# A change to a kernel

A Trainium2 kernel in raw Bass. Each change is traced through the code before it is run; then its result is given, and at the end why.

## The inputs

From the reference program:

~~~python
kernel_name = 'mk_adj_resnorm_d2_adj_r2_ad8b26'
_drawn_inputs = setup_inputs
def setup_inputs(seed: int=0):
    np.random.seed(seed)
    _w = jnp.asarray
    def _rec_inputs():
        import jax
        import jax.numpy as jnp
        _gk = jax.random.key(seed)
        x = -9.806e-05 + 1 * jax.random.normal(jax.random.fold_in(_gk, 1), (4096, 64), jnp.float32)
        _a = jax.random.bernoulli(jax.random.fold_in(_gk, 2), 0.000976562, (4096, 4096))
        _a = jnp.logical_or(_a, jnp.swapaxes(_a, -1, -2))
        _a = jnp.logical_or(_a, jnp.eye(4096, dtype=bool))
        adj = _a.astype(jnp.int32)
        return (x, adj)
    x, adj = _rec_inputs()
    def _L0_gnn_setup():
        import jax, jax.numpy as jnp
        import numpy as np
        ALPHA = 0.2
        NEG_BIG = -9000000000000000.0
        key = jax.random.key(seed)
        k1, k2, k3, k4, k5 = jax.random.split(key, 5)
        N, M, F_in, F_out = (4096, 4096, 64, 64)
        item_embs = jax.random.normal(k1, (N, F_in), dtype=jnp.float32)
        entity_embs = jax.random.normal(k2, (M, F_in), dtype=jnp.float32)
        adj = jax.random.randint(k3, (N, M), 0, 2, dtype=jnp.int32)
        W = jax.random.normal(k4, (F_in, F_out), dtype=jnp.float32)
        a = jax.random.normal(k5, (2 * F_out, 1), dtype=jnp.float32)
        return {'item_embs': item_embs, 'entity_embs': entity_embs, 'adj': adj, 'W': W, 'a': a}
    _L0_gnn_all = _L0_gnn_setup()
    _L0_gnn_in = {k: v for k, v in _L0_gnn_all.items() if k in ('entity_embs', 'W', 'a')}
    del _L0_gnn_all
    def _L1_gnn_setup():
        import jax, jax.numpy as jnp
        import numpy as np
        N = 6144
        IN_C = 64
        OUT_C = 64
        NEG_INF = -1000000000.0
        key = jax.random.key(seed)
        k1, k2, k3, k4 = jax.random.split(key, 4)
        x = jax.random.normal(k1, (N, IN_C), dtype=jnp.float32)
        edge_index = jax.random.randint(k2, (N, N), 0, 2, dtype=jnp.int32)
        weight_w = jax.random.normal(k3, (IN_C, OUT_C), dtype=jnp.float32) * (1.0 / np.sqrt(IN_C))
        weight_a = jax.random.normal(k4, (2 * OUT_C, 1), dtype=jnp.float32) * (1.0 / np.sqrt(OUT_C))
        bias = jnp.zeros((OUT_C,), dtype=jnp.float32)
        return {'x': x, 'edge_index': edge_index, 'weight_w': weight_w, 'weight_a': weight_a, 'bias': bias}
    _L1_gnn_all = _L1_gnn_setup()
    _L1_gnn_in = {k: v for k, v in _L1_gnn_all.items() if k in ('weight_w', 'weight_a', 'bias')}
    del _L1_gnn_all
    return {'x': x, 'adj': adj, 'L0_gnn_entity_embs': _L0_gnn_in['entity_embs'], 'L0_gnn_W': _L0_gnn_in['W'], 'L0_gnn_a': _L0_gnn_in['a'], 'L1_gnn_weight_w': _L1_gnn_in['weight_w'], 'L1_gnn_weight_a': _L1_gnn_in['weight_a'], 'L1_gnn_bias': _L1_gnn_in['bias']}
def setup_inputs(seed=0):
    import zlib
    import numpy as np
    out = dict(_drawn_inputs(seed))
    spreads = {'L1_gnn_bias': (0.0, 0.1)}
    factors = {}
    for name, (base, spread) in spreads.items():
        noise = np.random.default_rng([zlib.crc32(name.encode()), seed]).standard_normal(out[name].shape)
        drawn = base * np.exp(spread * noise) if base else spread * noise
        out[name] = jnp.asarray(drawn.astype(out[name].dtype))
    for name, factor in factors.items():
        out[name] = (out[name] * factor).astype(out[name].dtype)
    return out
~~~

## The kernel

This version passes the check below. Parts that the changes do not touch are left out, as marked.

~~~python
from contextlib import ExitStack
import concourse.bass as bass
from concourse import mybir
F32 = mybir.dt.float32
BF16 = mybir.dt.bfloat16
FP8 = mybir.dt.float8e4
I8 = mybir.dt.int8
I32 = mybir.dt.int32
ALU = mybir.AluOpType
ACT = mybir.ActivationFunctionType
AX = mybir.AxisListType
P = 128
ALPHAS = (0.2, 0.01)
LN_EPS = 1e-5
ONE_AS_INT8, HALF_AS_INT8 = 56.0, 48.0
MASK_MARGIN = 60.0
WIDTHS = ((4, 8, 8, 8, 4), (4, 8, 8, 8, 4))
SEEDS = ((29, 28, 28, 16, 26), (26, 18, 18, 10, 0))
def build(nc, x, adj, E, W0, a0, W1, a1, bias, out):
    N, F = x.shape
    F1 = F + 1
    G = 32
    JT = N // P
    chunks = [(l, sum(w[:c]), w[c]) for l, w in enumerate(WIDTHS) for c in range(len(w))]
    NCH = len(chunks)
    NC = len(WIDTHS[0])
    assert all(sum(w) == JT for w in WIDTHS)
    RT = max(max(w) for w in WIDTHS)
    CW = RT * P
    HALF = N // 2
    Q = 4
    QW = N // 2
    BY_ACT = (slice(0, 4), slice(4, 12, 2), slice(20, 28, 4))
    ACT_TILES = {rt for tiles in BY_ACT for rt in range(JT)[tiles]}
    AHEAD = 2 * (WIDTHS[0][0] + 1)
    SEED_AHEAD, NARROW_SEED_AHEAD = 2, 5
    LAG, NARROW_LAG = 2, 4
    SETUP_AT = 2
    SAVE_ACC, PROJECT, SAVE_O, TOTALS_W = 1, 3, 4, 5
    AFTER_WIDE = dict(reciprocal=7, elu=10, sums=13, squares=17, scores=22, rows=25)
    IN_LAST = dict(reciprocal=6, elu=9, sums=13, squares=17, scores=21, rows=23)
    IN_FIRST = dict(reciprocal=6, elu=8, sums=10, squares=13, scores=15, rows=17, maxima=19, second=21)
    IN_LAYER_1 = dict(reciprocal=7, sums=13, squares=18)
    BEHIND_FIRST = 2
    EARLY = (4, 5, 7, 8, 9, 10, 11, 12, 14, 15, 18, 19, 22, 24)
    GT = 4
    PB = 3
    ZB = 3
    AB = 3
    BANK = 512
    FIRSTS = (0, NC)
    LAST = NCH - 1
    KNOWN = JT - WIDTHS[0][-1]
    PART = WIDTHS[1][0]
    assert 2 * PART <= RT and PART // 2 * P <= 512 and max(w[0] for w in WIDTHS[1:]) == PART
    SPREAD = (NC - 2, NC - 1)
    u_scr = nc.dram_tensor("u_row_scratch", [N], BF16, kind="Internal").ap()
    s_scr = nc.dram_tensor("S_rows_scratch", [2, N], F32, kind="Internal").ap()
    with ExitStack() as ctx:
        def sb(name, shape, dt=F32):
            return ctx.enter_context(nc.sbuf_tensor(name, shape, dt))
        def sem(name):
            return ctx.enter_context(nc.semaphore(name))
        v = sb("v", [P, JT, N], FP8)
        v_bytes = v[:, :, :].bitcast(I8)
        adj_in = sb("adj_in", [P, AB, HALF], I32)
        u_row = sb("u_row", [P, N], BF16)
        S_row = sb("S_row", [P, 2, CW])
        PH = CW // 2 + 1
        Pm = sb("Pm", [P, 2 * PB * PH])
        VE = sb("VE", [P, JT, F])
        X = sb("X", [P, JT, F1])
        junk = sb("junk", [P, 2, QW], I8)
        D = sb("D", [P, 2, RT, P], BF16)
        identf = sb("identf", [P, P])
        identb = sb("identb", [P, P], BF16)
        o = sb("o", [P, RT, F1])
        tAB = sb("tAB", [P, RT * (F1 + F)])
        tA = tAB[:, 0:RT * F1].rearrange("p (r f) -> p r f", f=F1)
        tB = tAB[:, RT * F1:].rearrange("p (r f) -> p r f", f=F)
        acc_sums = tAB[:, 0:CW // 2]
        acc_dens = tAB[:, CW // 2:CW // 2 + 2 * P]
        wbc = sb("wbc", [P, 4, F])
        W1p = sb("W1p", [P, 2 * F1])
        W1_first = sb("W1_first", [P, F])
        pick = sb("pick", [P, 4])
        ones = sb("ones", [P, G])
        onesb = sb("onesb", [P, P], BF16)
        totW = sb("totW", [P, F1])
        t_col = sb("t_col", [P, JT])
        s_col = sb("s_col", [P, JT])
        S_col = sb("S_col", [P, 2, JT])
        tau_col = sb("tau_col", [P, 2, JT])
        ntau_col = sb("ntau_col", [P, 2, JT])
        ebias = sb("ebias", [P, 2, 2, JT])
        uS = sb("uS", [P, 2, JT])
        rowsU = sb("rowsU", [JT, P], BF16)
        rowsS = sb("rowsS", [JT, P])
        um = sb("um", [P, 2, RT, Q])
        um_known = sb("um_known", [P, PART])
        g_parts = sb("g_parts", [P, 2, PART], BF16)
        g_least = sb("g_least", [P, PART])
        part_weight = sb("part_weight", [P, 2 * PART])
        um8, T8, a8, A8, g8 = (sb(n, [P, RT]) for n in ("um8", "T8", "a8", "A8", "g8"))
        flag = sb("flag", [P, 2, RT])
        rden, tot1, mean, tot2, var, rstd, mhalf = (
            sb(n, [P, RT]) for n in ("rden", "tot1", "mean", "tot2", "var", "rstd", "mhalf"))
        u_unit = sb("u_unit", [P, JT])
# ... lines 109 to 125 left out
        SUMS = PART // 2 * P + 1
        assert all(w[0] == PART and 2 * w[0] <= RT for w in WIDTHS)
        totrep = tAB[F:2 * F, RT * (F1 + F) - 2 * P:]
        zps = ctx.enter_context(nc.psum_tensor("zps", [P, ZB, CW], F32))
        acc = ctx.enter_context(nc.psum_tensor("acc", [P, 2, BANK], F32))
# ... lines 131 to 146 left out
            sem(n) for n in ("ext_done", "ext_turned", "ext_diag_done", "ext_spread", "ebias_done"))
        uS_ready, uS_turned, rows_saved = sem("uS_ready"), sem("uS_turned"), sem("rows_saved")
        ones_set, totrep_saved = sem("ones_set"), sem("totrep_saved")
        totW_done, totW_saved = sem("totW_done"), sem("totW_saved")
        norm2_done, bound_done = sem("norm2_done"), sem("bound_done")
        parts_done, weights_done = sem("parts_done"), sem("weights_done")
        tanh_done, compared, max_done, D_ready = sem("tanh_done"), sem("compared"), sem("max_done"), sem("D_ready")
        turned, z_done, exp_done, pv_done = sem("turned"), sem("z_done"), sem("exp_done"), sem("pv_done")
        seed_done = sem("seed_done")
        acc_saved, proj_done, o_saved = sem("acc_saved"), sem("proj_done"), sem("o_saved")
        flag_added, rden_done, elu_in = sem("flag_added"), sem("rden_done"), sem("elu_in")
        negative_done, elu_done = sem("negative_done"), sem("elu_done")
        y_done, mean_done, sq_done, var_done = sem("y_done"), sem("mean_done"), sem("sq_done"), sem("var_done")
        rstd_done, new_done = sem("rstd_done"), sem("new_done")
        sprod_done, tprod_done = sem("sprod_done"), sem("tprod_done")
        dve_chain, pool_chain = sem("dve_chain"), sem("pool_chain")
        block = ctx.enter_context(nc.Block())
        def layer(C):
            return chunks[C][0]
        def at(what, C):
            table = IN_FIRST if C == NC else IN_LAYER_1 if layer(C) else IN_LAST if C == NC - 1 else AFTER_WIDE
            return table.get(what)
        def R(C):
            return chunks[C][2]
        def xcols(C):
            return slice(chunks[C][1], chunks[C][1] + chunks[C][2])
        def rows(C):
            return slice(chunks[C][1] * P, (chunks[C][1] + chunks[C][2]) * P)
        def written(event):
            return 32 * min(event, SPREAD[0]) + 16 * max(event - SPREAD[0], 0)
        def segments(C):
            if C == NC:
                first_spread = rows(SPREAD[0]).start
                ends = [0, first_spread // 2, first_spread, KNOWN * P, N]
            elif C == NC + 1:
                ends = [0, QW, KNOWN * P, N]
            else:
                ends = [0, QW, N]
            return [slice(a, b) for a, b in zip(ends, ends[1:])]
        users = []
        for C in range(NCH):
            for J in range(JT):
                if C - 1 in FIRSTS:
                    users += [("totals W", layer(C))] * (J == TOTALS_W)
                if C:
                    users += [("sums", C - 1)] * (J == PROJECT)
                    if J == at("rows", C):
                        users += [("rows", C - 1)] + [("u", C - 1)] * (C - 1 in SPREAD)
                users += [("step", JT * C + J)]
        users += [("sums", LAST)]
        def narrow(C):
            return R(C) * P <= BANK
        def one_bank(user):
            return user[0] == "step" and narrow(user[1] // JT)
        place, users_before = {}, {}
        bank_user, next_bank = [None] * (2 * ZB), 0
        for user in users:
            n = 1 if one_bank(user) else 2
            next_bank += next_bank % n
            banks = [b % (2 * ZB) for b in range(next_bank, next_bank + n)]
            place[user] = banks[0]
            users_before[user] = [u for u in dict.fromkeys(bank_user[b] for b in banks) if u]
            for b in banks:
                bank_user[b] = user
            next_bank += n
        def buf(what, number):
            return place[what, number] // 2
        def mask_of(k):
            b = place["step", k]
            return zps[:, b // 2, b % 2 * BANK:b % 2 * BANK + R(k // JT) * P]
        def wait_buf(eng, what, number):
            for before, m in users_before[what, number]:
                eng.wait_ge({"step": exp_done, "sums": o_saved, "rows": rows_saved,
                             "totals W": totW_saved, "u": u_saved}[before],
                            {"rows": m + 2, "u": JT // GT + m - SPREAD[0] + 1}.get(before, m + 1))
        Pm_at, Pm_step_before = [], []
        half_step, next_half = [-1] * (2 * PB), 0
        for k in range(JT * NCH):
            n = 1 if narrow(k // JT) else 2
            next_half += next_half % n
            halves = [h % (2 * PB) for h in range(next_half, next_half + n)]
            Pm_at.append(halves[0] * PH)
            Pm_step_before.append(max(half_step[h] for h in halves))
            for h in halves:
                half_step[h] = k
            next_half += n
        def Pm_of(k, first, cols):
            return Pm[:, Pm_at[k] + first:Pm_at[k] + first + cols]
        seeded_steps = set()
        for C in range(NCH):
            may = [k for k in range(JT * C, JT * (C + 1)) if users_before["step", k]
                   and all(what == "step" and m >= JT * C for what, m in users_before["step", k])]
            n = min(SEEDS[layer(C)][C - FIRSTS[layer(C)]], len(may))
            seeded_steps |= {k for i, k in enumerate(may) if (i + 1) * n // len(may) > i * n // len(may)}
        def seed_ahead(C):
            return NARROW_SEED_AHEAD if narrow(C) else SEED_AHEAD
        seeds_at = {}
        for k in sorted(seeded_steps):
            seeds_at.setdefault(max(users_before["step", k][-1][1] + 1, k - seed_ahead(k // JT)), []).append(k)
        def seeded(k):
            return k in seeded_steps
        def seeds(k):
            return sum(seeded(i) for i in range(k))
        def wait_v(eng, H):
            by_act = sum(h // 2 in ACT_TILES for h in range(H + 1))
            if H // 2 in ACT_TILES:
                eng.wait_ge(tanh_done, by_act)
            else:
                eng.wait_ge(compared, H + 1 - by_act)
        def wait_S(eng, C):
            if C < 2:
                eng.wait_ge(S_first_landed[C], 16)
            else:
                eng.wait_ge(S_landed[C % 2], 16 * (C // 2))
        def group_tiles(C):
            return 2 if R(C) > 4 else 1
        def diagonals_of(C):
            return C + 1 + (C > NC)
        def flags_of(C):
            return C + 1 + (C >= NC)
        def u_bank(g):
            return zps[:, g // 2 % ZB, g % 2 * BANK:(g % 2 + 1) * BANK]
        def stored(C):
            return 16 * (C - NC + 1)
        def halves_at(C, J):
            if C + 1 >= NC:
                return []
            first, end = max(AHEAD, 2 * chunks[C + 1][1]), 2 * (chunks[C + 1][1] + R(C + 1))
            return [h for h in range(first, end) if (h - first) * 27 // (end - first) == J]
        def pieces_at(C, J):
            nxt = C + 1
            if C == NC - 1:
                early = [(NC, r, q) for q in range(2) for r in range(R(NC))] + [(NC + 1, r, 0) for r in range(R(NC + 1))]
                late = [(NC, r, 2) for r in range(R(NC))]
                return [piece for piece, step in zip(early, EARLY) if step == J] + \
                       [piece for i, piece in enumerate(late) if at("rows", C) + 2 + i == J]
            if C == NC:
                n = R(nxt)
                open_ = [(nxt, r, 0) for r in range(len(EARLY) - 2 * R(NC), n)] + [(nxt, r, 1) for r in range(n)]
                return [piece for i, piece in enumerate(open_) if 1 + i * 18 // len(open_) == J] + \
                       [(NC, r, 3) for r in range(R(NC)) if at("maxima", C) + r // 2 == J] + \
                       [(nxt, r, 2) for r in range(n) if at("second", C) + 1 + r * 7 // n == J]
            if nxt == NCH:
                return []
            n = 2 * R(nxt)
            return [(nxt, i // 2, i % 2) for i in range(n) if i * 29 // n + 1 == J]
        EXT_T, EXT_S = (0, slice(0, 2)), (1, slice(2, 3))
        def ext_places(event):
            n, cols = event
            w = cols.stop - cols.start
            return w, acc[0:w, 0, 0:P], acc[:, 0, 2 * P + 4 * n:2 * P + 4 * n + w]
        def chain(eng, sem_, count):
            def link(ins):
                count[0] += 1
                ins.then_inc(sem_, 1)
                eng.wait_ge(sem_, count[0])
            return link
        @block.sync
        def _(sp):
            def load_half(H):
                if H >= AB:
                    wait_v(sp, H - AB)
                sp.dma_start(adj_in[:, H % AB, :], adj[H // 2 * P:(H // 2 + 1) * P, H % 2 * HALF:(H % 2 + 1) * HALF])\
                    .then_inc(adj_landed[H % AB], 16)
            def load_S(C):
                if C >= 2:
                    sp.wait_ge(z_done, JT * (C - 1) - seeds(JT * (C - 1)))
                    sp.wait_ge(seed_done, seeds(JT * (C - 1)))
                if layer(C):
                    sp.wait_ge(scr_written, written(C - NC + 1))
                sp.dma_start(S_row[:, C % 2, 0:R(C) * P], s_scr[layer(C):layer(C) + 1, rows(C)]
                             .broadcast_to([P, R(C) * P])).then_inc(S_landed[C % 2], 16)
            def store_rows(C):
                sp.wait_ge(rows_saved, C + 2)
                if C not in SPREAD:
                    sp.dma_start(u_scr[rows(C)].rearrange("(n m) -> n m", m=P), rowsU[0:R(C), :])\
                        .then_inc(scr_written, 16)
                sp.dma_start(s_scr[1, rows(C)].rearrange("(n m) -> n m", m=P), rowsS[0:R(C), :])\
                    .then_inc(scr_written, 16)
            def load_u(C):
                sp.dma_start(u_row[:, rows(C)], u_scr[rows(C)].rearrange("(one n) -> one n", one=1)
                             .broadcast_to([P, R(C) * P])).then_inc(u_landed[C], 16)
            def store_out(C):
                sp.wait_ge(new_done, C + 1)
                sp.dma_start(out[rows(C), :].rearrange("(r p) f -> p r f", p=P), tB[:, 0:R(C), :])\
                    .then_inc(out_written, 16)
            sp.dma_start(wraw[:, 0, :], W0).then_inc(w_loaded, 16)
            for k in range(2):
                sp.dma_start(acol[:, k:k + 1], a0[k * F:(k + 1) * F, :]).then_inc(w_loaded, 16)
# ... lines 336 to 362 left out
        def epilogue(eng, ns, link, C, sums=None, squares=None, inverse=None):
# ... lines 364 to 367 left out
            def per_row(t):
                return t.unsqueeze(2).broadcast_to(b3)
            def per_feature(t):
                return t.unsqueeze(1).broadcast_to(b3)
            eng.wait_ge(totW_saved, layer(C) + 1)
            eng.wait_ge(proj_done, C + 1)
            eng.wait_ge(D_ready, flags_of(C))
# ... lines 375 to 387 left out
            if C == 0:
                eng.wait_ge(x_loaded, 16)
            if layer(C) == 0:
                ns.tensor_tensor(tBf, h, xs, ALU.add).then_inc(elu_in, 1)
                eng.wait_ge(negative_done, C + 1)
# ... lines 393 to 395 left out
                ns.tensor_tensor(tBf, tBf, h, ALU.add).then_inc(y_done, 1)
            else:
                ns.tensor_tensor(tBf, h, xs, ALU.add).then_inc(y_done, 1)
            if C == LAST:
# ... lines 400 to 402 left out
            ns.tensor_tensor(tAf, tBf, tBf, ALU.mult).then_inc(sq_done, 1)
            (squares if C == LAST else inverse)(C)
            eng.wait_ge(rstd_done, C + 1)
            ns.tensor_tensor(xs if layer(C) == 0 else tBf, tBf, per_row(rstd[:, 0:n]), ALU.mult).then_inc(new_done, 1)
            if layer(C) == 0 and C not in SPREAD:
                eng.wait_ge(new_done, C + 1)
                ns.tensor_tensor(tAf, xs, per_feature(wbc[:, 2, :]), ALU.mult).then_inc(sprod_done, 1)
                ns.tensor_tensor(tBf, xs, per_feature(wbc[:, 3, :]), ALU.mult).then_inc(tprod_done, 1)
        def reciprocal(C):
            nc.vector.wait_ge(flag_added, C + 1)
            nc.vector.reciprocal(rden[:, 0:R(C)], o[:, 0:R(C), F]).then_inc(rden_done, 1)
        @block.gpsimd
        def _(pool):
# ... lines 416 to 432 left out
            def inverse(C):
                pool.wait_ge(var_done, C + 1)
                g.tensor_tensor(rstd[:, 0:R(C)], var[:, 0:R(C)], mhalf[:, 0:R(C)], ALU.pow).then_inc(rstd_done, 1)
# ... lines 436 to 452 left out
            for C in range(NCH):
# ... lines 454 to 456 left out
                if C == LAST:
                    inverse(C)
                else:
                    epilogue(pool, g, link, C, inverse=inverse)
        @block.scalar
        def _(act):
# ... lines 463 to 473 left out
            def convert(H):
                act.wait_ge(adj_landed[H % AB], 16 * (H // AB + 1))
                a.activation(v[:, H // 2, H % 2 * HALF:(H % 2 + 1) * HALF], adj_in[:, H % AB, :], ACT.Tanh,
                             bias=tanh_bias[:, :], scale=40.0, saturate=False).then_inc(tanh_done, 1)
            def save_rows(C):
                act.wait_ge(uS_turned, C + 2)
                if C:
                    act.wait_ge(scr_written, written(C))
                else:
                    act.wait_ge(S_first_written, 16)
                if C not in SPREAD:
                    a.activation(rowsU[0:R(C), :], zps[0:R(C), buf("rows", C), 0:P], ACT.Copy)
                a.activation(rowsS[0:R(C), :], zps[0:R(C), buf("rows", C), BANK:BANK + P], ACT.Copy)\
                    .then_inc(rows_saved, 1)
            def save_u(g, sl):
                act.wait_ge(uspread_done, g + 1)
                a.activation(u_row[:, sl], u_bank(g)[:, 0:sl.stop - sl.start], ACT.Copy).then_inc(u_saved, 1)
            def save_spread_u(C):
                act.wait_ge(uspread_done, JT // GT + C - SPREAD[0] + 1)
                act.wait_ge(max_done, 2 * JT)
                a.activation(u_row[:, rows(C)], zps[:, buf("u", C), 0:R(C) * P], ACT.Copy).then_inc(u_saved, 1)
            def weigh_parts():
                act.wait_ge(parts_done, 1)
                a.activation(part_weight[:, :], part_weight[:, :], ACT.Exp).then_inc(weights_done, 1)
            def save_totals(l):
                act.wait_ge(acc_saved, FIRSTS[l] + 1)
                for part in range(1 + l):
                    last = a.activation(totrep[:, part * P:(part + 1) * P],
                                        tAB[F:2 * F, (part + 1) * SUMS - 1:(part + 1) * SUMS].broadcast_to([F, P]),
                                        ACT.Copy)
                last.then_inc(totrep_saved, 1)
            def save_totals_W(l):
                act.wait_ge(totW_done, l + 1)
                if l:
                    act.wait_ge(flag_added, NC)
                a.activation(totW[:, 0:F], zps[:, buf("totals W", l), 0:F], ACT.Copy)\
                    .then_inc(totW_saved, 1)
            def save_acc(C):
# ... lines 512 to 517 left out
                if C == NC:
                    a.activation(tAB[:, 0:2 * SUMS].rearrange("p (part i) -> p part i", part=2), acc[:, :, 0:SUMS],
                                 ACT.Copy).then_inc(acc_saved, 1)
                    return
                cols = SUMS if C == 0 else w
                sums = a.activation(acc_sums[:, 0:cols], acc[:, 0, 0:cols], ACT.Copy)
                if layer(C):
                    sums.then_inc(acc_saved, 1)
                    return
# ... lines 527 to 529 left out
            def save_o(C):
# ... lines 531 to 536 left out
                if C == NC:
# ... lines 538 to 543 left out
                    return
                if layer(C):
                    for s in range(2):
                        last = a.activation(o[:, s * h:(s + 1) * h, :], z[:, 0:h * 2 * P]
# ... lines 548 to 556 left out
            def elu_exp(C):
                act.wait_ge(elu_in, C + 1)
                a.activation(tA[:, 0:R(C), 0:F], tB[:, 0:R(C), :], ACT.Relu, scale=-1.0).then_inc(negative_done, 1)
                act.wait_ge(negative_done, C + 1)
                a.activation(o[:, 0:R(C), 0:F], tA[:, 0:R(C), 0:F], ACT.Exp, scale=-1.0).then_inc(elu_done, 1)
# ... lines 562 to 568 left out
            for C in range(NCH):
                act.wait_ge(ebias_done, 3 + 3 * (C >= NC) + 3 * (C > NC))
                wait_S(act, C)
                for J in range(JT):
                    k = JT * C + J
                    if C:
# ... lines 575 to 578 left out
                        if J == at("elu", C):
                            elu_exp(C - 1)
                        if layer(C - 1) == 0 and J == at("rows", C) + 1:
                            save_rows(C - 1)
                            if C - 1 in SPREAD:
                                save_spread_u(C - 1)
                    if C - 1 in FIRSTS and J == PROJECT:
                        save_totals(layer(C))
                    if C - 1 in FIRSTS and J == TOTALS_W + 1:
                        save_totals_W(layer(C))
                    if C == NC and J == KNOWN - seed_ahead(C):
                        act.wait_ge(ebias_done, 9)
                    if C == NC and J == KNOWN:
                        weigh_parts()
                    for H in halves_at(C, J):
                        if H // 2 in ACT_TILES:
                            convert(H)
                    for n in seeds_at.get(k, []):
                        wait_buf(act, "step", n)
                        a.activation(mask_of(n), S_row[:, C % 2, 0:R(C) * P], ACT.Relu,
                                     bias=ntau_col[:, layer(C), n % JT:n % JT + 1]).then_inc(seed_done, 1)
                    if seeded(k):
                        act.wait_ge(turned, k + 1)
                    else:
                        act.wait_ge(z_done, k + 1 - seeds(k))
                    if Pm_step_before[k] >= 0:
                        act.wait_ge(pv_done, Pm_step_before[k] + 1)
                    a.activation(Pm_of(k, 0, R(C) * P), mask_of(k), ACT.Exp,
                                 bias=ebias[:, layer(C), int(seeded(k)), J:J + 1])\
                        .then_inc(exp_done, 1)
            save_acc(LAST)
            save_o(LAST)
        @block.vector
        def _(dve):
# ... lines 613 to 634 left out
            def ext_out(event):
                n, cols = event
                if cols.start == 0:
                    link(d.tensor_reduce(ext[:, 0:1], t_col[:, :], AX.X, ALU.max))
                    link(d.tensor_reduce(ext[:, 1:2], t_col[:, :], AX.X, ALU.min))
                if cols.stop == 3:
                    link(d.tensor_reduce(ext[:, 2:3], s_col[:, :], AX.X, ALU.min))
                negated = slice(max(cols.start, 1), cols.stop)
                d.tensor_scalar(ext[:, negated], ext[:, negated], -1.0, None, ALU.mult).then_inc(ext_done, 1)
            def ext_max(event):
                n, cols = event
                w, turned_ext, spread = ext_places(event)
                dve.wait_ge(ext_turned, n + 1)
                link(d.tensor_reduce(ext_row[0:w, :], turned_ext, AX.X, ALU.max))
                d.tensor_scalar(ext_diag[0:w, 0:w], identf[0:w, 0:w], ext_row[0:w, 0:1], None, ALU.mult)\
                    .then_inc(ext_diag_done, 1)
            def ext_in(event):
                n, cols = event
                w, turned_ext, spread = ext_places(event)
                dve.wait_ge(ext_spread, n + 1)
                link(d.tensor_copy(g3[:, cols], spread))
            def t_scalars(l, g):
                link(d.tensor_scalar(tmin[:, l:l + 1], g[1], -1.0, None, ALU.mult))
                link(d.tensor_tensor(halfR[:, l:l + 1], g[0], g[1], ALU.add))
                link(d.tensor_scalar(halfR[:, l:l + 1], halfR[:, l:l + 1], 0.5, MASK_MARGIN, ALU.mult, ALU.add))
            def s_scalars(l, g):
                al = ALPHAS[l]
                link(d.tensor_scalar(Alo1[:, :], g[2], -(1.0 - al), None, ALU.mult))
                link(d.scalar_tensor_tensor(Alo2[:, :], g[0], -al, Alo1[:, :], ALU.mult, ALU.add))
                link(d.scalar_tensor_tensor(Alo[:, :], g[0], -1.0, Alo2[:, :], ALU.mult, ALU.min))
                link(d.tensor_tensor(K[:, l:l + 1], Alo[:, :], halfR[:, l:l + 1], ALU.subtract))
            def t_columns(l, cols):
                al = ALPHAS[l]
                link(d.tensor_scalar(tau_col[:, l, cols], t_col[:, cols], 1.0 - al, None, ALU.mult))
                d.tensor_scalar(ntau_col[:, l, cols], t_col[:, cols], al - 1.0, None, ALU.mult).then_inc(ebias_done, 1)
            def s_columns(l, cols):
                al = ALPHAS[l]
                link(d.tensor_scalar(S_col[:, l, cols], s_col[:, cols], -(1.0 - al), None, ALU.mult))
                d.tensor_scalar(ebias[:, l, 0, cols], t_col[:, cols], al, K[:, l:l + 1], ALU.mult, ALU.add)\
                    .then_inc(ebias_done, 1)
                d.tensor_scalar(ebias[:, l, 1, cols], t_col[:, cols], K[:, l:l + 1], None, ALU.add)\
                    .then_inc(ebias_done, 1)
            def norms():
                link(d.tensor_tensor(wsq, wbc[:, 2:4, :], wbc[:, 2:4, :], ALU.mult))
                link(d.tensor_reduce(norm2[:, :], wsq, AX.X, ALU.add))
                d.tensor_scalar(norm2[:, :], norm2[:, :], 1.01 * F, 1.0, ALU.mult, ALU.add).then_inc(norm2_done, 1)
            def bounds():
                dve.wait_ge(bound_done, 1)
                g = bound[:, 1:2], bound[:, 1:2], bound[:, 0:1]
                link(d.tensor_scalar(uoff[:, 1:2], bound[:, 1:2], 1.0, None, ALU.add))
                t_scalars(1, g)
                s_scalars(1, g)
            def compare(H):
                dve.wait_ge(adj_landed[H % AB], 16 * (H // AB + 1))
                d.tensor_scalar(v[:, H // 2, H % 2 * HALF:(H % 2 + 1) * HALF], adj_in[:, H % AB, :], 0.0, 0.5,
                                ALU.is_gt, ALU.subtract, saturate=False).then_inc(compared, 1)
            maxima = [0]
            def row_max(C, r, q):
# ... lines 693 to 695 left out
                cols = segments(C)[q]
                if layer(C) == 0:
                    wait_v(dve, 2 * rt + q)
                if C == 0:
                    dve.wait_ge(u_saved, (q + 1) * QW // (GT * P))
                if C in (NC, NC + 1):
                    for c in range(NC):
                        if cols.start < rows(c).stop and rows(c).start < cols.stop:
                            if c in SPREAD:
                                dve.wait_ge(u_saved, JT // GT + c - SPREAD[0] + 1)
                            else:
                                dve.wait_ge(u_landed[c], 16)
                if at >= 2:
                    dve.wait_ge(max_done, at - 1)
                d.tensor_tensor_reduce(out=junk[:, at % 2, 0:cols.stop - cols.start],
                                       in0=v_bytes[:, rt, cols], in1=u_row[:, cols], scale=1.0, scalar=-3.0e38,
                                       op0=ALU.mult, op1=ALU.max, accum_out=um[:, C % 2, r, q:q + 1])\
                    .then_inc(max_done, 1)
            def row_terms(C, qs):
                l, xc, n = layer(C), xcols(C), R(C)
                al = ALPHAS[l]
                um8_, T_, a_, A_, g_ = (b[:, 0:n] for b in (um8, T8, a8, A8, g8))
                dve.wait_ge(max_done, maxima[0])
                link(d.tensor_reduce(um8_, um[:, C % 2, 0:n, qs], AX.X, ALU.max))
                link(d.tensor_tensor(T_, um8_, u_unit[:, xc], ALU.mult))
                link(d.tensor_scalar(T_, T_, uoff[:, l:l + 1], tmin[:, l:l + 1], ALU.subtract, ALU.max))
                link(d.scalar_tensor_tensor(a_, T_, -al, S_col[:, l, xc], ALU.mult, ALU.subtract))
                link(d.scalar_tensor_tensor(A_, T_, -1.0, a_, ALU.mult, ALU.min))
                link(d.scalar_tensor_tensor(g_, A_, K[:, l:l + 1], g_unit[:, xc], ALU.subtract, ALU.mult))
            def write_diagonals(C, first):
                for r in range(R(C)):
                    last = d.tensor_scalar(D[:, C % 2, first + r, :], identb[:, :], g8[:, r:r + 1], None, ALU.mult)
                last.then_inc(D_ready, 1)
            def write_flags(C, um8_):
                if C >= 2:
                    dve.wait_ge(flag_added, C - 1)
                link(d.tensor_scalar(flag[:, C % 2, 0:R(C)], um8_, 0.0, 1.0, ALU.is_lt, ALU.mult))
            def diagonals(C):
                row_terms(C, slice(0, len(segments(C)) - (C == NC)))
                if C >= 2:
                    dve.wait_ge(turned, JT * (C - 1))
                if C - 2 in SPREAD:
                    dve.wait_ge(uspread_done, JT // GT + C - 2 - SPREAD[0] + 1)
                if C == NC:
                    link(d.tensor_copy(um_known[:, :], um8[:, 0:PART]))
                    d.tensor_copy(g_parts[:, 0, :], g8[:, 0:PART])
                else:
                    write_flags(C, um8[:, 0:R(C)])
                write_diagonals(C, 0)
            def second_diagonals():
                row_terms(NC, slice(len(segments(NC)) - 1, len(segments(NC))))
                write_diagonals(NC, PART)
                link(d.tensor_copy(g_parts[:, 1, :], g8[:, 0:PART]))
                link(d.tensor_tensor(um_known[:, :], um_known[:, :], um8[:, 0:PART], ALU.max))
                write_flags(NC, um_known[:, :])
                link(d.tensor_tensor(g_least[:, :], g_parts[:, 0, :], g_parts[:, 1, :], ALU.min))
                for part in range(2):
                    last = d.tensor_tensor(part_weight[:, part * PART:(part + 1) * PART], g_least[:, :],
                                           g_parts[:, part, :], ALU.subtract)
                last.then_inc(parts_done, 1)
            def u_diagonals(C):
                n = R(C)
                dve.wait_ge(turned, JT * (C + 1))
                dve.wait_ge(uS_ready, C + 2)
                d.tensor_tensor(D[:, C % 2, 0:n, :], identb[:, :].unsqueeze(1).broadcast_to([P, n, P]),
                                uS[:, 0, 0:n].unsqueeze(2).broadcast_to([P, n, P]), ALU.mult).then_inc(udiag_done, 1)
            def sums(C):
                dve.wait_ge(y_done, C + 1)
                link(d.tensor_reduce(tot1[:, 0:R(C)], tB[:, 0:R(C), :], AX.X, ALU.add))
                d.tensor_scalar(mean[:, 0:R(C)], tot1[:, 0:R(C)], -1.0 / F, None, ALU.mult).then_inc(mean_done, 1)
            def squares(C):
                dve.wait_ge(sq_done, C + 1)
                link(d.tensor_reduce(tot2[:, 0:R(C)], tA[:, 0:R(C), 0:F], AX.X, ALU.add))
                d.tensor_scalar(var[:, 0:R(C)], tot2[:, 0:R(C)], 1.0 / F, LN_EPS, ALU.mult, ALU.add)\
                    .then_inc(var_done, 1)
# ... lines 771 to 788 left out
            ext_in(EXT_T)
            link(d.tensor_scalar(uoff[:, 0:1], g3[:, 1:2], 1.0, None, ALU.add))
            d.tensor_scalar(uS[:, 0, :], t_col[:, :], uoff[:, 0:1], None, ALU.add).then_inc(uT_ready, 1)
            dve.wait_ge(uT_turned, 1)
            d.tensor_copy(rowsU[:, :], acc[0:JT, 1, 3 * P:4 * P]).then_inc(uT_saved, 1)
            extremes = g3[:, 0:1], g3[:, 1:2], g3[:, 2:3]
            t_scalars(0, extremes)
            t_columns(0, slice(0, JT))
            dve.wait_ge(x_loaded, 16)
            link(d.tensor_tensor(xprod, X[:, :, 0:F], wbc[:, 0, :].unsqueeze(1).broadcast_to([P, JT, F]), ALU.mult))
            link(d.tensor_reduce(s_col[:, :], xprod, AX.X, ALU.add))
            d.tensor_scalar(uS[:, 1, :], s_col[:, :], -(1.0 - ALPHAS[0]), None, ALU.mult).then_inc(uS_ready, 1)
            ext_out(EXT_S)
            dve.wait_ge(memsets, 11)
            for n in range(2 * R(0)):
                if n == 1:
                    dve.wait_ge(uS_turned, 1)
                    d.tensor_copy(rowsS[:, :], acc[0:JT, 1, 0:P]).then_inc(rows_saved, 1)
                    ext_max(EXT_S)
                if n == 2:
                    ext_in(EXT_S)
                    s_scalars(0, extremes)
                    s_columns(0, slice(0, JT))
                row_max(0, n // 2, n % 2)
            diagonals(0)
            for C in range(NCH):
                wait_S(dve, C)
                nxt = C + 1
                for J in range(JT):
                    k = JT * C + J
                    if C:
                        if J == at("reciprocal", C) + BEHIND_FIRST * (C - 1 in FIRSTS):
                            reciprocal(C - 1)
                        if J == at("sums", C):
                            sums(C - 1)
                        if J == at("squares", C):
                            squares(C - 1)
                        if J == at("scores", C):
                            scores(C - 1)
                            if C - 1 in SPREAD:
                                cols = slice(0 if C == NC - 1 else KNOWN, xcols(C - 1).stop)
                                u_diagonals(C - 1)
                                t_columns(1, cols)
                                s_columns(1, cols)
                    elif J == 8:
                        norms()
                    elif J == 14:
                        bounds()
                    if not seeded(k):
                        dve.wait_ge(turned, k + 1)
                        z = mask_of(k)
                        d.scalar_tensor_tensor(z, S_row[:, C % 2, 0:R(C) * P], tau_col[:, layer(C), J:J + 1], z,
                                               ALU.max, ALU.add).then_inc(z_done, 1)
                    for H in halves_at(C, J):
                        if H // 2 not in ACT_TILES:
                            compare(H)
                    if C == NC and J == at("second", C):
                        second_diagonals()
                    for piece in pieces_at(C, J):
                        row_max(*piece)
                    if J == JT - 2 and nxt < NCH:
                        diagonals(nxt)
            epilogue(dve, d, link, LAST, sums, squares)
        @block.tensor
        def _(pe):
            t = nc.tensor
            pe.wait_ge(w_loaded, 96)
            pe.wait_ge(ident_done, 2)
            for l in range(2):
                last = t.transpose(zps[0:F, l, 0:F], wraw[:, l, :], identf[0:F, 0:F])
            last.then_inc(wT_turned, 1)
            pe.wait_ge(arep_done, 4)
            pe.wait_ge(wT_saved, 1)
            for k in range(4):
                last = t.matmul(zps[:, 1, BANK + k * F:BANK + (k + 1) * F], arep[:, k, :], wT[:, k // 2, :],
                                start=True, stop=True)
            last.then_inc(wbc_done, 1)
            def turn_rows(C):
                pe.wait_ge(uS_ready, C + 2)
                wait_buf(pe, "rows", C)
                z, n = buf("rows", C), R(C)
                if C not in SPREAD:
                    t.transpose(zps[0:n, z, 0:P], uS[:, 0, 0:n], identf[:, :])
                t.transpose(zps[0:n, z, BANK:BANK + P], uS[:, 1, 0:n], identf[:, :]).then_inc(uS_turned, 1)
            def spread_u_rows(g):
                if g >= 2 * ZB:
                    pe.wait_ge(u_saved, g - 2 * ZB + 1)
                for i in range(GT):
                    n = g * GT + i
                    last = t.matmul(u_bank(g)[:, i * P:(i + 1) * P], identb[0:JT, n:n + 1].broadcast_to([JT, P]),
                                    rowsU[:, :], start=True, stop=True)
                last.then_inc(uspread_done, 1)
            def spread_u(C):
                pe.wait_ge(udiag_done, C - SPREAD[0] + 1)
                wait_buf(pe, "u", C)
                for r in range(0, R(C), GT):
                    last = t.matmul(zps[:, buf("u", C), r * P:(r + GT) * P], onesb[:, :],
                                    D[:, C % 2, r:r + GT, :].rearrange("p n m -> p (n m)"), start=True, stop=True)
                last.then_inc(uspread_done, 1)
            def turn_ext(event):
                n, cols = event
                w, turned_ext, spread = ext_places(event)
                pe.wait_ge(ext_done, n + 1)
                t.transpose(turned_ext, ext[:, cols], identf[:, :]).then_inc(ext_turned, 1)
            def spread_ext(event):
                n, cols = event
                w, turned_ext, spread = ext_places(event)
                pe.wait_ge(ext_diag_done, n + 1)
                t.matmul(spread, ones[0:w, 0:1].broadcast_to([w, P]), ext_diag[0:w, 0:w], start=True, stop=True)\
                    .then_inc(ext_spread, 1)
            def totals_W(l):
                pe.wait_ge(totrep_saved, l + 1)
                wait_buf(pe, "totals W", l)
                if l:
                    pe.wait_ge(W1p_done, 2)
                for part in range(1 + l):
                    last = t.matmul(zps[:, buf("totals W", l), 0:F], totrep[:, part * P:(part + 1) * P],
                                    (identf[F:2 * F, F:2 * F], W1p[F:2 * F, F1:F1 + F])[l],
                                    start=part == 0, stop=part == l)
                last.then_inc(totW_done, 1)
            def project(C):
                pe.wait_ge(acc_saved, C + 1)
                wait_buf(pe, "sums", C)
                z = buf("sums", C)
                if layer(C):
                    pe.wait_ge(W1p_done, 2)
                    for r in range(R(C) // 2 * (1 + (C == NC))):
                        at = r * P + int(C == NC and r >= PART // 2)
                        last = t.matmul(zps[:, z, r * 2 * P:r * 2 * P + 2 * F1], tAB[:, at:at + P],
                                        W1p[:, :], start=True, stop=True)
                    last.then_inc(proj_done, 1)
                    return
                for r in range(R(C) // 2):
                    t.matmul(zps[:, z, r * P:(r + 1) * P], acc_sums[:, r * P:(r + 1) * P],
                             identf[:, :], start=True, stop=True)
                n, groups = group_tiles(C), R(C) // group_tiles(C)
                for r in range(n):
                    last = t.matmul(zps[:, z, BANK + r * 4:BANK + r * 4 + groups],
                                    acc_dens[0:groups * G, r * P:(r + 1) * P], pick[0:groups * G, 0:groups],
                                    start=True, stop=True)
                last.then_inc(proj_done, 1)
            def product(k):
                C, J = k // JT, k % JT
                if J == 0:
                    if C == 0:
                        pe.wait_ge(rows_saved, 1)
                    else:
                        pe.wait_ge(acc_saved, C)
                pe.wait_ge(exp_done, k + 1)
                V, w = (VE[:, J, :], X[:, J, 1:F1])[layer(C)], R(C) // 2 * P
                second = C == NC and J >= KNOWN
                first, end = J == KNOWN * second, J == JT - 1 or (C == NC and J == KNOWN - 1)
                if C in FIRSTS and J == 0:
                    pe.wait_ge(ones_set, layer(C) + 1)
                for s in range(2):
                    cols = SUMS if C in FIRSTS else w
                    for f in range(0, F, G):
                        last = t.matmul(acc[s * F + f:s * F + f + G, int(second), 0:cols], V[:, f:f + G],
                                        Pm_of(k, s * w, cols), start=first, stop=end)
                if layer(C):
                    last.then_inc(pv_done, 1)
                    return
                w = group_tiles(C) * P
                for q in range(R(C) * P // w):
                    last = t.matmul(acc[q * G:(q + 1) * G, 1, 0:w], ones[:, :],
                                    Pm_of(k, q * w, w), start=first, stop=end)
                last.then_inc(pv_done, 1)
            def last_product(C, J, of):
                if narrow(C) and of == C:
                    return JT * C + J - (NARROW_LAG if J % 2 else JT)
                return JT * C + J - LAG
            pe.wait_ge(memsets, 12)
            turn_ext(EXT_T)
            spread_ext(EXT_T)
            pe.wait_ge(uT_ready, 1)
            t.transpose(acc[0:JT, 1, 3 * P:4 * P], uS[:, 0, 0:JT], identf[:, :]).then_inc(uT_turned, 1)
            pe.wait_ge(uT_saved, 1)
            pe.wait_ge(wbc_saved, 1)
            for g in range(JT // GT):
                spread_u_rows(g)
            pe.wait_ge(uS_ready, 1)
# ... lines 970 to 975 left out
            for C in range(NCH):
                pe.wait_ge(D_ready, diagonals_of(C))
                for J in range(JT):
                    k = JT * C + J
                    if C - 1 in FIRSTS and J == TOTALS_W:
                        totals_W(layer(C))
                    if C:
                        if J == PROJECT:
                            project(C - 1)
                        if J == at("rows", C):
                            turn_rows(C - 1)
                            if C - 1 in SPREAD:
                                spread_u(C - 1)
                    second = C == NC and J >= KNOWN
                    if second and J == KNOWN:
                        pe.wait_ge(D_ready, diagonals_of(C) + 1)
                    if seeded(k):
                        pe.wait_ge(seed_done, seeds(k) + 1)
                    else:
                        wait_buf(pe, "step", k)
                    mask = mask_of(k)
                    for r in range(R(C)):
                        last = t.matmul(mask[:, r * P:(r + 1) * P],
                                        v[:, chunks[C][1] + r, J * P:(J + 1) * P], D[:, C % 2, PART * second + r, :],
                                        start=(r * P % BANK == 0 and not seeded(k)), stop=True,
                                        skip_group_check=True)
                    last.then_inc(turned, 1)
                    while next_product <= last_product(C, J, next_product // JT):
# ... lines 1004 to 1008 left out
_INS = ["x", "adj", "L0_gnn_entity_embs", "L0_gnn_W", "L0_gnn_a", "L1_gnn_weight_w", "L1_gnn_weight_a", "L1_gnn_bias"]
def kernel(**inputs):
# ... lines 1011 to 1015 left out
    for name in _INS:
        a = _np.ascontiguousarray(inputs[name])
        arrays[f"in_{name}"] = a
        args.append(nc.dram_tensor(f"in_{name}", a.shape, mybir.dt.from_np(a.dtype), kind="ExternalInput").ap())
    out = nc.dram_tensor("out", inputs["x"].shape, F32, kind="ExternalOutput").ap()
# ... lines 1021 to 1024 left out
~~~

## The check

Each version is built for the chip and then run in the instruction-level simulator with its race detector on. The run must end, and the outputs must be finite and agree with the reference within bounds. A version can fail by a data race, a semaphore race, a deadlock, NaN or inf, wrong values, a read of memory that it has not written, or a refusal by the build. The simulator fills memory that was never written with NaN and refuses most reads of bytes that still belong to an earlier tile. The race detector takes semaphore waits and drains, with what follows from them, as order. Queue order serves between TensorE's matmuls and transposes, except in the row-tile case below; on another engine it does not order a compute instruction's write after an earlier compute instruction's read, whatever the distance. It also counts as data races, when nothing orders them, two engines on one PSUM bank and 32-partition quadrant, reads included; two matmuls from different row tiles of one tiling mode into one bank and quadrant; and two Pool instructions in which different Q7 cores both read or both write the same 16 partitions, the cores being counted from each operand's start partition. A wait on an engine's compute instruction covers its earlier compute instructions. Most reads of SBUF or PSUM bytes last written under another tensor's name are refused, padding included.

## Change 1, to the kernel above

~~~diff
--- before.py
+++ after.py
@@ -15,7 +15,7 @@
 ONE_AS_INT8, HALF_AS_INT8 = 56.0, 48.0
 MASK_MARGIN = 60.0
 WIDTHS = ((4, 8, 8, 8, 4), (4, 8, 8, 8, 4))
-SEEDS = ((29, 28, 28, 16, 26), (26, 18, 18, 10, 0))
+SEEDS = ((29, 28, 28, 16, 24), (26, 18, 18, 10, 0))
 def build(nc, x, adj, E, W0, a0, W1, a1, bias, out):
     N, F = x.shape
     F1 = F + 1
@@ -234,15 +234,19 @@
             return Pm[:, Pm_at[k] + first:Pm_at[k] + first + cols]
         seeded_steps = set()
         for C in range(NCH):
-            may = [k for k in range(JT * C, JT * (C + 1)) if users_before["step", k]
-                   and all(what == "step" and m >= JT * C for what, m in users_before["step", k])]
+            first = JT * C if layer(C) or not narrow(C) else 0
+            may = [k for k in range(JT * C + 2 * (first < JT * C), JT * (C + 1)) if (users_before["step", k] or C == 0)
+                   and all(what == "step" and m >= first for what, m in users_before["step", k])]
             n = min(SEEDS[layer(C)][C - FIRSTS[layer(C)]], len(may))
             seeded_steps |= {k for i, k in enumerate(may) if (i + 1) * n // len(may) > i * n // len(may)}
         def seed_ahead(C):
             return NARROW_SEED_AHEAD if narrow(C) else SEED_AHEAD
-        seeds_at = {}
+        seeds_at, seeds_from = {}, 0
         for k in sorted(seeded_steps):
-            seeds_at.setdefault(max(users_before["step", k][-1][1] + 1, k - seed_ahead(k // JT)), []).append(k)
+            C, J = k // JT, k % JT
+            free = max((m + 1 for what, m in users_before["step", k]), default=0)
+            seeds_from = max(seeds_from, JT * C, free, k - min(seed_ahead(C), J // 2 + 1))
+            seeds_at.setdefault(seeds_from, []).append(k)
         def seeded(k):
             return k in seeded_steps
         def seeds(k):
@@ -876,7 +880,7 @@
                 for i in range(GT):
                     n = g * GT + i
                     last = t.matmul(u_bank(g)[:, i * P:(i + 1) * P], identb[0:JT, n:n + 1].broadcast_to([JT, P]),
-                                    rowsU[:, :], start=True, stop=True)
+                                    rowsU[:, :], start=i == 0, stop=True, skip_group_check=True)
                 last.then_inc(uspread_done, 1)
             def spread_u(C):
                 pe.wait_ge(udiag_done, C - SPREAD[0] + 1)
~~~

### Trace

1. Hunks in order.
 - `SEEDS`: the count for chunk 4 goes from 26 to 24.
 - `may`: narrow layer-0 chunks (C = 0 and 4) get `first = 0`. Chunk 4 starts two steps in, and chunk 0 admits steps with no earlier user. This touches zps masks, `seed_done` and `z_done`.
 - `seeds_at`: the ACT trip for each seed is now a running maximum of the chunk start, the bank's free trip and a shorter lead.
 - `spread_u_rows`: only `i == 0` keeps `start=True`, with `skip_group_check`. This touches zps banks 0 to 5 during setup.

2. Chunk 0 placement. R(0)=4, so a mask is 512 columns, one bank, and step k lies in bank k % 6. No other user comes before k=32.
 - `may` held k=6..31 (26 steps); now it holds all 32, and n=min(29,32)=29.
 - `(i+1)*29//32 > i*29//32` fails at i=0, 10 and 21, so those three stay unseeded.
 - New seeds with no earlier user are k=1..5, in banks 1..5.

3. When ACT issues them.
 - k=1: lead min(5,1)=1, trip 0. k=2: lead 2, trip 0. k=3 and 4: trip 1. k=5: trip 2.
 - k=6: lead 4, free = 0+1, trip 2. k=7: trip 3. k=8: trip 3, free 3. k=9: trip 4, free 4. k=11: trip 6, free 6. k=31: trip 26, free 26.
 - Issue order equals k order because of the running maximum, so PE's `seed_done >= seeds(k)+1` names the right seed. Every trip is no later than its k.

4. Are the has_written bits set for a first matmul with `start=False` into banks 1..5? The Trainium skill's PSUM page says a flagged first matmul clears bits over the whole 2 KiB bank, and one without the flag adds only where the bit is set.
 - Under the old code each of the four spread matmuls cleared the bank, leaving bits only on the last 128 columns; seeds elsewhere would have been overwritten.
 - Now i=0 clears and writes columns 0..127. i=1..3 find clear bits, overwrite and set theirs. All 512 columns on 128 partitions end set.
 - g=0..5 cover banks 0..5, and g=6,7 repeat banks 0 and 1. u values remain right because i=1..3 meet cleared columns. All four contract over the same 32 rows, so they are one row tile.
 - ACT's seed leaves bits alone, so the step matmuls add to the Relu data.

5. What orders the new ACT writes of banks 1..5 after setup, given that `wait_buf` is empty for them? Earlier accesses are PE's spread, then ACT's own read in `save_u`. Queue order on ACT does not serve for a write after a read, so a semaphore path is needed.
 - DVE's `row_max(0, 0, 0)` waits `u_saved` at 4, and `row_max(0, 0, 1)` waits at 8.
 - Both precede the n==2 branch, where `s_columns` makes the second and third `ebias_done` increments.
 - ACT starts chunk 0 with `ebias_done >= 3`. So all eight `save_u` reads are complete, and each had waited `uspread_done`. The path closes.
 - Earlier `wT` and `wbc` uses of zps lie before PE's spread through `wT_saved` and `wbc_saved`. Lines 970 to 975 are left out.

6. Operands of the early seeds. `S_row[:, 0]` is covered by `wait_S(act, 0)` before the trip loop. `ntau_col` layer 0 is `t_columns`' increment, within the 3. The bias table `ebias[:, 0, 1]` is the third increment. All precede trip 0.

7. Chunk 4. Are bits and order sound where a seed follows a chunk-3 step?
 - `users_before` must be all "step" entries, so banks last used by "sums", "rows" or "u" are excluded. Those banks' next step begins with `start=True`.
 - A chunk-3 step is 1024 columns, with four 128-column matmuls per bank, so each bank has every bit set whether that step was seeded or not.
 - A narrow predecessor also writes its full bank. Partial users of a bank therefore never directly precede a seed.
 - `wait_buf(act, "step", n)` waits `exp_done >= m+1`, on ACT's own earlier exp; that exp had waited for `z_done` or `turned`. PE, DVE and ACT accesses of the bank are ordered.
 - The earliest trip is 128, after `wait_S(act, 4)`, so S_row slot 0 holds chunk 4. `free` is at most 128 for any chunk-3 predecessor.

8. Do the counts still close? `z_done` waits use `k+1-seeds(k)`; an unseeded k=10 asks 11-9=2, met by steps 0 and 10. DVE skips seeded steps by the same set. `load_S(2)` asks `z_done >= 32-29 = 3` and `seed_done >= 29`. Both are reached in chunk 0.

9. Can the earlier seeding deadlock? A narrow Pm half returns after six steps, so exp k in chunk 0 needs product k-6.
 - PE issues it once J-4 reaches k-6 at an odd J, at about trip k-2 or k-1, before needing anything from exp k.
 - PE at step J needs the seed issued at ACT trip J-5 (J of 8 and up), behind exp J-6, which needs product J-12. That was issued by trip J-7. Trips 0 to 2 need no product.
 - In chunk 4, around "rows" and "u" at J=23, four banks are taken, so a bank returns after about two steps and the seed goes at k-1, behind exp k-2. PE has already turned k-2.
 - ACT's `save_rows` and `save_spread_u` at J=24 wait on PE work issued before step 23, whose seeds come no later than trip 23. No cycle.

10. Wide chunks and layer 1: `first` stays `JT * C`, so `may` is unchanged. A min(2, J//2+1) lead only matters at J below 2. For chunk 5, J=28 has its seed at trip 23 or later, and ACT waits `ebias_done` 9 at J = 28-5 = 23 before the seeds. Closed.

11. Build side: `skip_group_check=True` is already an argument of the step matmul. No new memory or operand kinds appear.

12. Weighing. The riskiest new access is ACT's unguarded write of banks 1..5 at trips 0 to 2. It is closed by `act.wait_ge(ebias_done, 3 ...)` following DVE's `u_saved` wait of 8, and its accumulation by `start=i == 0`. No fault survives; the forecast is a pass, with the remaining risk in the omitted setup lines.

Verdict before the run: it passes the check (chance of passing: 85 in 100).

### Result

The version passed the check. It also gave the right result on a Trainium2 chip.

## Why change 1 passed

A near version failed with a data race:

~~~text
PsumBankConflict: PSUM bank conflict (core 0): PE WRITE(zps) and the earlier Activation READ(zps) both use PSUM bank 0, partitions 0-31, and nothing orders them: the earlier instruction is Activation instruction #301 and engine PE is only synchronized with Activation instructions through #300.
Prior Instruction I-1227 : ACT Activation wait:S[pv_done]>=127 out=[dt.float32@Pm_set+2052:[[3078, 128], [1, 512]]] in=[dt.float32@zps_set:[[3072, 128], [1, 512]], dt.float32@ebias_set+34:[[128, 128], [1, 1]], 1, 0] func=ActivationFunctionType.Exp  update:S[exp_done]++1
[cut]
~~~

From that version to this one:

~~~diff
--- before.py
+++ after.py
@@ -242,9 +242,10 @@
         def seed_ahead(C):
             return NARROW_SEED_AHEAD if narrow(C) else SEED_AHEAD
-        seeds_at = {}
+        seeds_at, seeds_from = {}, 0
         for k in sorted(seeded_steps):
             C, J = k // JT, k % JT
             free = max((m + 1 for what, m in users_before["step", k]), default=0)
-            seeds_at.setdefault(max(JT * C, free, k - min(seed_ahead(C), J // 2 + 1)), []).append(k)
+            seeds_from = max(seeds_from, JT * C, free, k - min(seed_ahead(C), J // 2 + 1))
+            seeds_at.setdefault(seeds_from, []).append(k)
         def seeded(k):
             return k in seeded_steps
~~~

The easiest place to break is the order in which ACT issues seeds. PE matches a seed by count, `pe.wait_ge(seed_done, seeds(k) + 1)`, so ACT must issue seeds in step order. That rule comes from the code; the bank conflict rule is the checker's.

The order is kept by `seeds_from = max(seeds_from, JT * C, free, ...)`. The near version lacked the running maximum. The message's `ebias_set+34` (layer 0, seeded table, J=2) makes the ACT read the exp of step 130, in bank 0. The "sums" user then takes banks 2 and 3, so steps 131 and 132 take banks 4 and 5, 133 takes bank 0 and 134 bank 1. Step 133 follows 130: `free` is 131, so its trip is 131. Step 134 follows 126: `free` is 127 and 134-4 is 130, so its trip is 130.

Seed 134 was therefore issued before exp 130, and seed 133 after it. PE's count for step 133 was met by seed 134, which fits coverage through #300 with the exp being #301. The PE write is likely step 133's matmul; the message does not print it. With the running maximum both seeds go at trip 131, 133 first.

The new seeds in banks 1 to 5 also hold: `start=i == 0` leaves the written bits set, as the PSUM page describes.

The trace in hindsight. Step 3 decided it: "Issue order equals k order because of the running maximum", which is the property whose absence broke the near version. The step showed it with chunk 0 trips only; the inversion at steps 133 and 134 of chunk 4, caused by the "sums" user, was not worked, and step 12 ranked another access as riskiest. The pass settles for this run the doubts of steps 4 and 5 (bits left by setup, the `ebias_done` path) and the deadlock question of step 9, whose placements around J=23 were approximate. Step 5 rested in part on the left-out lines 970 to 975 and on the partly left-out `row_max`.

To carry over. When a change moves the trip at which items are issued and a consumer identifies them by a semaphore count, recompute the trips around every extra bank user and check that issue order still equals the counted order.
